# A change to a kernel

A Trainium2 kernel in raw Bass. Each change is traced through the code before it is run; then its result is given, and at the end why.

## The inputs

The reference program's inputs, by name, type and shape:

~~~text
L0_attn_x: float32 [4, 512, 256]
L0_attn_W_K: float32 [16, 128, 256]
L0_attn_W_Q: float32 [16, 128, 256]
L0_attn_W_V: float32 [16, 128, 256]
L0_attn_W_O: float32 [256, 2048]
L0_ffn_down_w: float32 [256, 128]
L0_ffn_down_b: float32 [128]
L0_ffn_up_w: float32 [128, 256]
L0_ffn_up_b: float32 [256]
L0_ffn_router_w: float32 [256, 8]
L0_ffn_router_b: float32 [8]
L0_ffn_shared_w1: float32 [128, 128]
L0_ffn_shared_b1: float32 [128]
L0_ffn_shared_w2: float32 [128, 128]
L0_ffn_shared_b2: float32 [128]
L0_ffn_core_w: float32 [256, 256]
L0_ffn_core_b: float32 [256]
L0_ffn_e0_w1: float32 [128, 128]
L0_ffn_e0_b1: float32 [128]
L0_ffn_e0_w2: float32 [128, 128]
L0_ffn_e0_b2: float32 [128]
L0_ffn_e1_w1: float32 [128, 256]
L0_ffn_e1_b1: float32 [256]
L0_ffn_e1_w2: float32 [256, 128]
L0_ffn_e1_b2: float32 [128]
L0_ffn_e2_w1: float32 [128, 384]
L0_ffn_e2_b1: float32 [384]
L0_ffn_e2_w2: float32 [384, 128]
L0_ffn_e2_b2: float32 [128]
L0_ffn_e3_w1: float32 [128, 512]
L0_ffn_e3_b1: float32 [512]
L0_ffn_e3_w2: float32 [512, 128]
L0_ffn_e3_b2: float32 [128]
L0_ffn_e4_w1: float32 [128, 128]
L0_ffn_e4_b1: float32 [128]
L0_ffn_e4_w2: float32 [128, 128]
L0_ffn_e4_b2: float32 [128]
L0_ffn_e5_w1: float32 [128, 256]
L0_ffn_e5_b1: float32 [256]
L0_ffn_e5_w2: float32 [256, 128]
L0_ffn_e5_b2: float32 [128]
L0_ffn_e6_w1: float32 [128, 384]
L0_ffn_e6_b1: float32 [384]
L0_ffn_e6_w2: float32 [384, 128]
L0_ffn_e6_b2: float32 [128]
L0_ffn_e7_w1: float32 [128, 512]
L0_ffn_e7_b1: float32 [512]
L0_ffn_e7_w2: float32 [512, 128]
L0_ffn_e7_b2: float32 [128]
L0_c: float32 [4, 256]
L0_wmod: float32 [256, 1536]
~~~

## The kernel

This version passes the check below. Parts that the changes do not touch are left out, as marked.

~~~python
from contextlib import ExitStack
import concourse.bass as bass
from concourse import mybir
F32 = mybir.dt.float32
F32R = mybir.dt.float32r
U32 = mybir.dt.uint32
ALU = mybir.AluOpType
ACT = mybir.ActivationFunctionType
AX = mybir.AxisListType
B, S, D, H, DH = 4, 512, 256, 16, 128
NU = B * H
NG = 4
HID = [128, 256, 384, 512, 128, 256, 384, 512]
NC = sum(HID) // 128
ORDER = [3, 2, 0, 1, 4, 5, 6, 7]
PLACE = [n for n, e in enumerate(ORDER) for _ in range(HID[e] // 128)]
LAG = 4
FIRST_ACC = 6
EULER = 2.718281828459045
WARM = 60, 16, 12
INV = 1.0 / float(DH) ** 0.5
BIG = 3.0e38
F_W1, F_DOWN, F_CORE, F_SH1, F_SH2, F_UP, F_RT = 0, 2560, 2816, 3328, 3456, 3584, 3840
F_END = 3856
W2_END = NC * 128
C_ID, C_MASK, C_EXM, C_IOTA, C_COST, C_RB, C_ONE, C_END = 0, 128, 640, 800, 808, 816, 824, 832
B_DOWN, B_SH1, B_B1, B_SH2, B_END = 0, 1, 2, 22, 23
P_OFF = [0, 128, 384, 768]
S_AT = [(1, 0), (2, 256), (1, 128), (0, 0)]
S_ORDER = [(1, [0, 2]), (0, [3]), (2, [1])]
T_BLK = [(0, 4), (4, 3), (8, 2), (7, 1)]
def unit(u):
    return u // 16, (u % 16) // 4, u % 4
# ... lines 34 to 36 left out
    def put(where, i, *events):
        where.setdefault(i, []).extend(events)
# ... lines 39 to 68 left out
        for ev in events:
# ... lines 70 to 73 left out
        def add(*events):
            for ev in events:
                plan.append(ev)
                if steps and ev[0] in ("S", "q", "wo", "z", "v"):
                    plan.extend(steps.pop(0))
# ... lines 79 to 95 left out
    def put(t, j, *events):
        at.setdefault((t, j), []).extend(events)
    def router(b, steps, weights):
        first, exps, rest = steps
        put(*first, ("r", b))
        put(first[0], first[1] + 1, ("rs", b, 1), ("rs", b, 2))
        for c in range(4):
            put(exps[0], exps[1] + c, ("rp", b, c))
        for k, j in enumerate(rest[1], 3):
            put(rest[0], j, ("rs", b, k))
        put(*weights, ("wt", b))
# ... lines 107 to 166 left out
def EXP_OF(n):
    t, j = divmod(n, NC + 1)
    return t, (0 if j == 0 else 1 + PLACE[j - 1])
MISC = {"h": True, "q": True, "k": True, "v": True, "z": True, "wo": False, "h2": True, "r": False,
        "dn": True, "up": False, "wt": False, "D": False, "mg": False, "ms": False, "dt": False}
BY_V = (0, 1, 21, 22)
ACT_NM = ((0, 1), (1, 0), (1, 1), (6, 0), (6, 1), (7, 0), (7, 1))
NB_AT = {0: 1, 1: 2, 6: 3, 7: 4}
OWN = [("acc", B - 1, 8)]
def build(nc, x, ct, wmod, wat, wfa, wfb, cst, bcol, b2, ub, cb, out, scr, scw):
# ... lines 177 to 179 left out
    for n, ev in enumerate(plan):
        if ev[0] in MISC:
# ... lines 182 to 195 left out
    with ExitStack() as ctx:
        def sb(name, cols, dt=F32, parts=128):
            return ctx.enter_context(nc.sbuf_tensor(name, [parts, cols], dt))
        def sem(name):
            return ctx.enter_context(nc.semaphore(name))
        hh, hl = sb("hh", 4096, F32R), sb("hl", 4096, F32R)
        W = [sb("W0", 8192, F32R), sb("W1", 8192, F32R)]
        X = sb("X", 4096)
# ... lines 204 to 215 left out
        sm = sb("sm", 4)
        nb = sb("nb", 4)
        ri = sb("ri", 4)
        wg = sb("wg", 128)
        rt = sb("rt", 256)
        ebase = sb("ebase", 32)
        ru = sb("ru", 32, U32)
        g0 = sb("g0", 20 + 160)
        sb("spare", 8)
        Dz = sb("Dz", 128, mybir.dt.bfloat16)
        Dm = sb("Dm", 128, F32R, parts=96)
        g0z = sb("g0z", 320, F32R)
        with ExitStack() as att:
            def sa(name, cols, dt=F32):
                return att.enter_context(nc.sbuf_tensor(name, [128, cols], dt))
            qk = sa("qk", 2048, F32R)
            PB = sa("PB", 1280)
            pt0 = sa("pth0", 1280, F32R), sa("ptl0", 1280, F32R)
            vh, vl = sa("vh", 2048, F32R), sa("vl", 2048, F32R)
            pt1 = sa("pth1", 1280, F32R), sa("ptl1", 1280, F32R)
            pth, ptl = [pt0[0], pt1[0]], [pt0[1], pt1[1]]
            zt = sa("zt", 2048, F32R)
        ur = sb("ur", 2048, F32R)
        Gr = sb("Gr", 4096, F32R)
        G4h = sb("G4h", 512, F32R)
        gob = sb("gob", 256)
        ol, oh = sb("ol", 512, F32R), sb("oh", 512, F32R)
        wgw, G4l = sb("wgw", 512, F32R), sb("G4l", 512, F32R)
        prod = sb("prod", 1024)
        gxh, gxl = sb("gxh", 2048, F32R), sb("gxl", 2048, F32R)
        PS = [ctx.enter_context(nc.psum_tensor(f"S{n}", [128, 512], F32)) for n in range(3)]
        PT = [ctx.enter_context(nc.psum_tensor(f"T{n}", [128, 512], F32)) for n in range(2)]
        M = [ctx.enter_context(nc.psum_tensor(f"M{n}", [128, 512], F32)) for n in range(3)]
        HID_AT = PS + M[2:]
        ident = cc[:, C_ID:C_ID + 128]
        Yt = gab[:, 1024:2304]
        mask = cc[:, C_MASK:C_MASK + 512]
# ... lines 253 to 260 left out
        s_pt = [sem("s_pt0"), sem("s_pt1")]
        s_ph, s_pl, s_pv = sem("s_ph"), sem("s_pl"), sem("s_pv")
        s_v, s_a, s_mh = sem("s_v"), sem("s_a"), sem("s_mh")
        s_ve, s_r0, s_xn = sem("s_ve"), sem("s_r0"), sem("s_xn")
# ... lines 265 to 276 left out
        s_fin, s_out = sem("s_fin"), sem("s_out")
        def bank(ev):
            return (M + PT)[bank_no[ev]]
        def hi_done(eng, n):
            eng.wait_ge(s_w1, 1) if n == 1 else eng.wait_ge(s_wh, n + (n == 0))
        def lo_done(eng, n):
            if n in BY_V:
                eng.wait_ge(s_wd, 1 + BY_V.index(n))
            else:
                eng.wait_ge(s_wl, n - 1)
        def hT(b, k):
            s = slice(b * 1024 + k * 512, b * 1024 + k * 512 + 512)
            return hh[:, s], hl[:, s]
        def hTc(b, k, c):
            s = slice(b * 1024 + k * 512 + c * 128, b * 1024 + k * 512 + c * 128 + 128)
            return hh[:, s], hl[:, s]
        def wt(slot, at, n):
            return W[slot][:, at:at + n], W[slot][:, 4096 + at:4096 + at + n]
        def z_half(u, c2):
            e = u % 2
            return 2 * e + c2 if u // 2 % 2 == 0 else e + 2 * c2
        def zs(u):
            if u == NU - 2:
                both = ur[:, 1024:2048].rearrange("p (s a n) -> p s a n", s=2, a=2)
                return both[:, :, 0], both[:, :, 1]
            n, m = z_half(u, 0), z_half(u, 1)
            both = zt[:].rearrange("p (s a n) -> p s a n", s=4, a=2)[:, n:m + 1:m - n]
            return both[:, :, 0], both[:, :, 1]
        def zc(u, c2, c):
            if u == NU - 2:
                o = 1024 + c2 * 512 + 128 * c
                return ur[:, o:o + 128], ur[:, o + 256:o + 384]
            o = z_half(u, c2) * 512 + 128 * c
            return zt[:, o:o + 128], zt[:, o + 256:o + 384]
        def P_blocks(i, j0, n):
            a = P_OFF[i] + 128 * j0
            return PB[:, a:a + 128 * n].rearrange("p (j s c) -> p j c s", s=32, c=4)
        def Y_blocks(k, n):
            return Yt.rearrange("p (c k r) -> p k c r", c=4, k=10)[:, k:k + 3 * n - 2:3]
        def pt_block(t, j):
            k, n = T_BLK[j]
            return t[:].rearrange("p (b k r) -> p k b r", b=4, k=10)[:, k:k + n]
        def u_at(t):
            o = (t % 2) * 1024
            return ur[:, o:o + 512], ur[:, o + 512:o + 1024]
        def gx_at(t, k):
            o = (t % 2) * 1024 + k * 512
            return gxh[:, o:o + 512], gxl[:, o:o + 512]
        def acc_at(t):
            return stage[:, 1024 + (t % 2) * 512:1536 + (t % 2) * 512]
        def Gs(n):
            k = (n + 2) % 5
            if k == 4:
                return G4h[:], G4l[:]
            return Gr[:, k * 1024:k * 1024 + 512], Gr[:, k * 1024 + 512:k * 1024 + 1024]
        def wb_at(i):
            o = (i % 4 > 1) * 512
            return (gab if i % 4 in (0, 3) else tmp)[:, o:o + 512]
        def wT(t):
            return rows_r[0:96, (t % 2) * 512:512 + (t % 2) * 512]
        def wF(t):
            return fb[0:8, 0:512]
        def xn_at(ev):
            return stage[:, 0:1024] if ev[:2] in (("h2", 2), ("h2", 3)) else tmp[:]
        def lane(pair, a, n):
            return pair[0][:, a:a + n], pair[1][:, a:a + n]
        def piece(n):
            if n < 16:
                return wat[n // 4][:, (n % 4) * 1024:(n % 4) * 1024 + 1024], (n // 4) % 2, (n % 4) * 1024, 1024
            if n < 20:
                a = (n - 16) * 1024
                w = min(1024, F_END - a)
                return wfa[:, a:a + w], 0, a, w
            a = (n - 20) * 1024
            w = min(1024, W2_END - a)
            return wfb[:, a:a + w], 1, a, w
        def piece_after(n):
            if n < 8:
                return None
            if n < 20:
                return ("wo", 8 * (n // 4) - 9, 1)
            return (("q", NU - 1), ("k", NU - 1), ("v", NU // 2 - 1, 1))[n - 20]
        tmp_read = [use[("h", b, 1)] + 1 for b in range(B)] + [use[("h2", b, 1)] + 1 for b in range(B)]
        block = ctx.enter_context(nc.Block())
        @block.sync
        def _(sp):
            def load(n):
                src, _, _, w = piece(n)
                sp.dma_start(stage[:, (n % 2) * 1024:(n % 2) * 1024 + w], src).then_inc(s_st[n % 2], 16)
            def load_x(b):
                sp.dma_start(X[:, b * 1024:b * 1024 + 1024], x[:, b * 1024:b * 1024 + 1024]).then_inc(s_x[b], 16)
# ... lines 368 to 376 left out
            for ev in plan:
# ... lines 378 to 389 left out
                elif ev[0] == "wl":
                    i = ev[1]
                    sp.wait_ge(s_ws[i // 8], 16)
                    if i in (0, 3):
                        sp.wait_ge(me, use[("wo", NU // 2 - 5 + 4 * (i == 3), 1)] + 1)
                    elif i < 3:
                        sp.wait_ge(mf, use[("h2", 1, 1)] + 1)
# ... lines 397 to 400 left out
                elif ev[0] == "tr":
# ... lines 402 to 405 left out
                    for b in range(4):
                        src = Yt[32 * b:32 * b + 32, :].rearrange("p (c n) -> p c n", c=4)
                        sp.dma_start(ptl[u % 2][:, 320 * b:320 * b + 320].bitcast(F32), src).then_inc(s_pt[u % 2], 16)
                elif ev == ("z", NU - 1):
                    sp.wait_ge(s_gd, 32)
                    sp.wait_ge(s_pt[1], 64 * (NU // 2))
                    flat = scr[1].rearrange("(o b) n -> o (b n)", o=1)
                    sp.dma_start(gab[:, 1024:2048], flat.broadcast_to([128, 1024])).then_inc(s_gb, 16)
# ... lines 414 to 420 left out
        def _(pool):
# ... lines 422 to 430 left out
            for ev in plan:
                if ev[0] == "st" and ev[2] == 3:
                    if ln_no == 0:
                        pool.wait_ge(s_mh, 2)
# ... lines 435 to 437 left out
                if ev[0] == "mg":
                    rg, g1, g2 = fb[0:4, 0:512], gab[0:4, 0:512], gab[0:4, 512:1024]
                    pool.wait_ge(s_ob, 2)
                    pool.wait_ge(me, use[ev] + 1)
                    pool.tensor_scalar(g2, rg, 0.0, 0.5, ALU.is_ge, ALU.subtract).then_inc(s_gr, 1)
                    pool.wait_ge(s_gr, 1)
                    pool.tensor_tensor(g1, rg, g2, ALU.mult).then_inc(s_gr, 1)
# ... lines 445 to 451 left out
                if ev[0] == "mh":
                    pool.wait_ge(s_gd, 32)
                    flat = scr[0].rearrange("(o b) n -> o (b n)", o=1)
                    pool.dma_start(gab[:, 0:1024], flat.broadcast_to([128, 1024])).then_inc(s_g, 16)
                if ev[0] == "acc" and ev[2] > 0 and ev not in OWN:
                    _, t, e = ev
                    i = 8 * t + e - 1
                    pool.wait_ge(s_ac, acc_no[(t, e)] + 1)
                    pool.wait_ge(s_pa, i) if i else None
                    pool.tensor_tensor(acc_at(t), acc_at(t), prod[:, (i % 2) * 512:(i % 2) * 512 + 512],
                                       ALU.add).then_inc(s_pa, 1)
                if ev[0] == "rp" or ev[0] == "rs" and ev[2] == 9:
                    pool.wait_ge(s_rt, 15 * ev[1] + (3 if ev[0] == "rp" else 10))
                    if ev[0] == "rp":
                        w, dst, src = 8, rt[:, 64 + 8 * ev[2]:72 + 8 * ev[2]], rt[:, 32 + 8 * ev[2]:40 + 8 * ev[2]]
                    else:
                        w, dst, src = 4, rt[:, 168:172], rt[:, 160:164]
                    pool.tensor_tensor(dst, ebase[:, 0:w], src, ALU.pow).then_inc(s_le, 1)
                if ev == ("wh", 1):
                    _, slot, a, w = piece(1)
                    pool.wait_ge(s_st[1], 16)
                    pool.tensor_copy(wt(slot, a, w)[0], stage[:, 1024:2048]).then_inc(s_w1, 1)
                if ev[0] == "wh" and ev[1] not in BY_V:
                    n = ev[1]
                    _, slot, a, w = piece(n)
                    hi, lo = wt(slot, a, w)
                    hi_done(pool, n)
                    pool.tensor_tensor(lo, stage[:, (n % 2) * 1024:(n % 2) * 1024 + w], hi.bitcast(F32),
                                       ALU.subtract).then_inc(s_wl, 1)
                if ev[0] == "wx" or ev[0] == "wo" and ("wx",) + ev[1:] not in plan:
                    _, p, c2 = ev
                    a = unit(2 * p)[1] * 1024 + c2 * 512
                    pool.wait_ge(me, use[("wo", p, c2)] + 1)
                    if p:
                        pool.wait_ge(s_y, 2 * p + c2 - 1)
                    pool.tensor_tensor(X[:, a:a + 512], X[:, a:a + 512], fb[:, c2 * 512:c2 * 512 + 512],
                                       ALU.add).then_inc(s_y, 1)
                if ev[0] == "pt":
                    u = ev[1]
                    for c in range(0 if u == NU - 2 else 2):
                        s = slice(640 * c, 640 * c + 640)
                        pool.wait_ge(s_ph, 2 * u + c + 1)
                        pool.tensor_tensor(ptl[u % 2][:, s], ptl[u % 2][:, s].bitcast(F32),
                                           pth[u % 2][:, s].bitcast(F32), ALU.subtract).then_inc(s_pl, 1)
                if ev[0] == "hs":
                    _, t, k = ev
                    pool.wait_ge(me, use[("h2", t, 1)] + 1)
                    pool.wait_ge(mf, use[("h2", 3, 1)] + 1)
                    a, l = hT(t, k)
                    pool.wait_ge(s_xg, 2 * t + k)
                    pool.tensor_tensor(stage[:, 0:512], a.bitcast(F32), l.bitcast(F32), ALU.add).then_inc(s_hs, 1)
                if ev[0] == "xb":
                    t = ev[1]
                    g = gab[:, 1024 + t * 256:1280 + t * 256]
                    if t:
                        pool.wait_ge(s_xb, 2 * t)
                    pool.wait_ge(s_xn, 2 * (B + t) + 2)
                    pool.wait_ge(s_gb, 16)
                    pool.tensor_tensor(gob[:], oub[:], g, ALU.mult).then_inc(s_xb, 1)
                    pool.wait_ge(s_xb, 2 * t + 1)
                    y = X[:, t * 1024:t * 1024 + 1024].rearrange("p (a n) -> p a n", a=4)
                    gg = gob[:].rearrange("p (a n) -> p a n", a=1)
                    pool.tensor_tensor(y, y, gg.broadcast_to([128, 4, 256]), ALU.add).then_inc(s_xb, 1)
                if ev[0] == "up" and ev[1] < B - 1:
                    _, t, c = ev
                    y = X[:, t * 1024 + c * 512:t * 1024 + c * 512 + 512]
# ... lines 518 to 521 left out
        def _(act):
            act.dma_start(sil[:, 0:8], ct).then_inc(s_ct, 16)
            def exps(u, ns):
                for n in ns:
                    bk, chunks = S_ORDER[n]
                    act.wait_ge(s_M, 3 * u + n + 1)
                    if u > 0 and n == 0:
                        act.wait_ge(s_ty, u)
                    for i in chunks:
                        w = 128 * (i + 1)
                        a = S_AT[i][1]
                        ins = act.activation(PB[:, P_OFF[i]:P_OFF[i] + w], PS[bk][:, a:a + w], ACT.Exp,
                                             bias=nb[:, i:i + 1], scale=-1.0, accum_out=sm[:, i:i + 1])
                    ins.then_inc(s_E, 1)
            for ev in plan:
# ... lines 537 to 540 left out
                elif kind == "b1":
                    act.wait_ge(s_bc, 16)
                    act.activation(g0[:, 0:20], bc[:, B_B1:B_B1 + 20], ACT.Gelu).then_inc(s_g0, 1)
                elif kind == "wh" and ev[1] != 1:
                    n = ev[1]
                    _, slot, a, w = piece(n)
                    act.wait_ge(s_st[n % 2], 16 * (n // 2 + 1))
                    if piece_after(n):
                        act.wait_ge(mf, use[piece_after(n)] + 1)
                    act.copy(wt(slot, a, w)[0], stage[:, (n % 2) * 1024:(n % 2) * 1024 + w]).then_inc(s_wh, 1)
                elif kind == "nm" and ev[1:] in ACT_NM:
                    _, n, k = ev
                    b = n % B
                    dst = stage if n >= 6 else tmp
                    act.wait_ge(s_nb, NB_AT[n])
                    if n == 6:
                        act.wait_ge(s_wd, 1 + BY_V.index(22))
                    elif n and k == 0:
                        act.wait_ge(mf, tmp_read[n - 1])
                    for c in (2 * k, 2 * k + 1):
                        s = slice(b * 1024 + 256 * c, b * 1024 + 256 * c + 256)
                        ins = act.activation(dst[:, 256 * c:256 * c + 256], X[:, s], ACT.Identity,
                                             bias=rs[:, 8 + c:9 + c], scale=rs[:, 4 + c:5 + c])
                    ins.then_inc(s_xn, 1)
                elif kind in ("h", "h2"):
# ... lines 566 to 569 left out
                        act.wait_ge(s_mc, 1)
                    bias = modt[:, o + 4 * k + b:o + 4 * k + b + 1]
                    scale = modt[:, o + 8 + 4 * k + b:o + 9 + 4 * k + b]
                    act.activation(hT(b, k)[0], bank(ev)[:], ACT.Identity, bias=bias, scale=scale).then_inc(mh, 1)
                    act.activation(bank(ev)[:], bank(ev)[:], ACT.Identity, bias=bias, scale=scale).then_inc(s_v, 1)
                elif kind == "norm":
                    u = ev[1]
                    act.wait_ge(s_ri, u + 1)
                    for i in (1, 0, 2, 3):
                        p = PB[:, P_OFF[i]:P_OFF[i] + 128 * (i + 1)]
                        act.activation(p, p, ACT.Copy, scale=ri[:, i:i + 1]).then_inc(s_P3, 1)
                elif kind in ("q", "k", "v", "z"):
                    act.wait_ge(mf, use[ev] + 1)
                    if kind == "q":
                        dst = qk[:, 0:512]
                    elif kind == "k":
                        dst = qk[:, 1024:1536]
                    elif kind == "v":
                        o = (ev[1] % 2) * 1024 + ev[2] * 512
                        dst = vh[:, o:o + 512]
                    else:
                        dst = zs(ev[1])[0]
                    src = bank(ev)[:].rearrange("p (s n) -> p s n", s=2) if kind == "z" else bank(ev)[:]
                    act.copy(dst, src).then_inc(mh, 1)
                    if kind == "q" and ev[1] >= 2:
                        exps(ev[1] - 1, [1, 2])
                elif kind == "ex" or kind == "S" and ev[1] < NU - 1:
                    u = ev[1]
                    exps(u, [0] if 1 <= u < NU - 1 else [0, 1, 2])
                elif kind == "ra":
                    act.wait_ge(s_rt, 3)
                    act.activation(rt[:, 64:96], rt[:, 32:64], ACT.Exp).then_inc(s_ra, 1)
                elif kind == "pt":
                    u = ev[1]
                    act.wait_ge(s_pt[u % 2], 64 * (u // 2 + 1))
                    for c in range(2):
                        s = slice(640 * c, 640 * c + 640)
                        act.copy(pth[u % 2][:, s], ptl[u % 2][:, s].bitcast(F32)).then_inc(s_ph, 1)
                elif kind == "dn":
                    t = ev[1]
                    act.wait_ge(mf, use[ev] + 1)
                    if t:
                        act.wait_ge(me, use[("dn", t - 1)] + 1)
                    act.activation(u_at(t)[0], bank(ev)[:], ACT.Gelu,
                                   bias=bc[:, B_DOWN:B_DOWN + 1]).then_inc(mh, 1)
                    act.activation(bank(ev)[:], bank(ev)[:], ACT.Gelu,
                                   bias=bc[:, B_DOWN:B_DOWN + 1]).then_inc(s_v, 1)
                elif kind == "gx":
                    _, t, k = ev
                    act.wait_ge(s_xl, 2 * t + k)
                    if t >= 2:
                        act.wait_ge(mf, use[("up", t - 2, 1)] + 1)
                    act.wait_ge(s_hs, 2 * t + k + 1)
                    act.activation(stage[:, 512:1024], stage[:, 0:512], ACT.Gelu).then_inc(s_v, 1)
                    act.activation(gx_at(t, k)[0], stage[:, 0:512], ACT.Gelu).then_inc(s_xg, 1)
                elif kind == "w1":
# ... lines 626 to 628 left out
                    if n == 3:
                        act.wait_ge(s_ty, NU)
                    act.wait_ge(s_f1, n + 1)
                    act.activation(Gs(n)[0], HID_AT[n % 4][:], ACT.Gelu, bias=bias).then_inc(s_gh, 1)
                    act.activation(HID_AT[n % 4][:], HID_AT[n % 4][:], ACT.Gelu, bias=bias).then_inc(s_v, 1)
        @block.tensor
        def _(pe):
            def mm3(o, lhs, rhs, start, stop, **kw):
                pe.matmul(o, lhs[0], rhs[0], start=start, stop=False, **kw)
                pe.matmul(o, lhs[0], rhs[1], start=False, stop=False, **kw)
                return pe.matmul(o, lhs[1], rhs[0], start=False, stop=stop, **kw)
            pe.wait_ge(s_z, 1)
            def warm(n):
                for _ in range(n):
                    pe.matmul(PT[0][:, 0:128], Dz[:], Dz[:], start=True, stop=True)
            warm(WARM[0])
            ln_no = 0
            for ev in plan:
                kind = ev[0]
                if kind in MISC:
                    m = use[ev]
                    o = bank(ev)
                    if used_before[ev] and kind != "dt":
                        pe.wait_ge(me, use[used_before[ev]] + 1)
                if kind == "mod":
# ... lines 654 to 688 left out
                elif kind in ("q", "k"):
# ... lines 690 to 695 left out
                    for k in range(2):
                        if k and h == 0:
                            pe.wait_ge(me, use[("h", b, 1)] + 1)
                        ins = mm3(o[:], wt(g % 2, a + 512 * k, 128), hT(b, k), k == 0, k == 1)
                    ins.then_inc(mf, 1)
                elif kind == "v":
                    _, p, c2 = ev
                    g, b, h = unit(2 * p)
                    lo_done(pe, 4 * g + 2)
                    for c in range(2):
                        for k in range(2):
                            ins = mm3(o[:, 256 * c:256 * c + 256], hTc(b, k, 2 * c2 + c),
                                      wt(g % 2, 2048 + 512 * k + 128 * h, 256), k == 0, k == 1)
                    ins.then_inc(mf, 1)
                elif kind == "S":
                    u = ev[1]
                    pe.wait_ge(me, use[("k", u)] + 1)
                    if u == 0:
                        pe.wait_ge(s_mc, 1)
                    q = (qk[:, 0:512], qk[:, 512:1024])
                    kk = (qk[:, 1024:1536], qk[:, 1536:2048])
                    for n, (bk, chunks) in enumerate(S_ORDER):
                        if u > 0:
                            pe.wait_ge(s_E, 3 * u - 3 + n + 1)
                        for i in chunks:
                            a, w = S_AT[i][1], 128 * (i + 1)
                            ins = mm3(PS[bk][:, a:a + w], lane(q, 128 * i, 128), lane(kk, 0, w), True, True)
                        ins.then_inc(s_S, 1)
                elif kind == "z":
                    u = ev[1]
                    h = u % 4
                    pe.wait_ge(me, use[("v", u // 2, 1)] + 1)
                    va = (u // 2 % 2) * 1024 + (u % 2) * 128
                    if u == NU - 2:
                        pe.wait_ge(s_pv, 2)
                    else:
                        pe.wait_ge(s_pl, 2 * u + 2 - 2 * (u > NU - 2))
                    for j in range(4):
                        ins = mm3(o[:, 128 * j:512], (vh[:, va + 256 * j:va + 256 * j + 128],
                                                      vl[:, va + 256 * j:va + 256 * j + 128]),
                                  (pt_block(pth[u % 2], j), pt_block(ptl[u % 2], j)), j == 0, j == 3)
                    ins.then_inc(mf, 1)
                elif kind == "wo":
                    _, p, c2 = ev
                    g = unit(2 * p)[0]
                    pe.wait_ge(me, use[("z", 2 * p + 1)] + 1)
                    lo_done(pe, 4 * g + 3)
                    for c in range(2):
                        for n in range(2):
                            h = (2 * p + n) % 4
                            ins = mm3(o[:, 256 * c:256 * c + 256], zc(2 * p + n, c2, c),
                                      wt(g % 2, 3072 + 256 * h, 256), n == 0, n == 1)
                    ins.then_inc(mf, 1)
                elif kind == "r":
                    b = ev[1]
                    lo_done(pe, 19)
                    pe.wait_ge(me, use[("h2", b, 1)] + 1)
                    both = W[0][:].rearrange("p (a n) -> p a n", a=2)
                    for c in range(4):
                        oo = o[:, 16 * c:16 * c + 16].rearrange("p (a n) -> p a n", a=2)
                        for k in range(2):
                            l, w = hTc(b, k, c), both[:, :, F_RT + 8 * k:F_RT + 8 * k + 8]
                            pe.matmul(oo, l[0], w, start=(k == 0), stop=False)
                            ins = pe.matmul(oo, l[1], w, start=False, stop=(k == 1))
                    ins.then_inc(mf, 1)
                elif kind == "dn":
# ... lines 762 to 764 left out
                    for k in range(2):
                        ins = mm3(o[:], wt(0, F_DOWN + 128 * k, 128), hT(t, k), k == 0, k == 1)
                    ins.then_inc(mf, 1)
                elif kind == "w1":
# ... lines 769 to 776 left out
                    else:
                        pe.wait_ge(s_E, 3 * NU)
                    a = F_SH1 if j == 0 else F_W1 + 128 * (j - 1)
                    mm3(HID_AT[n % 4][:], wt(0, a, 128), u_at(t), True, True).then_inc(s_f1, 1)
                elif kind == "w2":
                    n = ev[1]
                    t, j = divmod(n, NC + 1)
                    X_ = acc_no[EXP_OF(n)]
                    first, last = first_chunk[EXP_OF(n)] == n, last_chunk[EXP_OF(n)] == n
                    pe.wait_ge(s_gl, n + 1)
                    if t == 0 and j and (j - 1) % 8 == 0:
                        lo_done(pe, 20 + (j - 1) // 8)
                    if first:
                        pe.wait_ge(s_ac, X_ - 1) if X_ >= 2 else pe.wait_ge(me, use[last_of[3 + X_]] + 1)
                    w = wt(0, F_SH2, 128) if j == 0 else wt(1, 128 * (j - 1), 128)
                    ins = mm3(PT[X_ % 2][:], w, Gs(n), first, last)
                    if last:
                        ins.then_inc(s_o, 1)
                elif kind == "dta":
                    o = bank(("dt",))
                    if ev[1] == 0:
                        lo_done(pe, 22)
# ... lines 799 to 821 left out
                elif kind == "ug":
                    _, t, c2 = ev
                    o = bank(("up", t, c2))
                    pe.wait_ge(me, use[used_before[("up", t, c2)]] + 1)
                    pe.wait_ge(s_xl, 2 * t + 2)
                    for c in range(2):
# ... lines 828 to 831 left out
                elif kind == "up":
                    _, t, c2 = ev
                    pe.wait_ge(s_xl, 2 * t + 2)
                    for c in range(2):
                        cx = 2 * c2 + c
                        oo = o[:, 256 * c:256 * c + 256]
                        for k in range(2 if t < B - 1 else 0):
                            mm3(oo, lane(gx_at(t, k), 128 * cx, 128), wt(0, F_CORE + 256 * k, 256), k == 0, False)
                        pe.wait_ge(s_oc, t + 1 + (c2 if t == B - 1 else 0))
                        ins = mm3(oo, lane((oh, ol), 128 * cx, 128), wt(0, F_UP, 256), False, c == 1 or t < B - 1)
                    ins.then_inc(mf, 1)
        @block.vector
        def _(v):
            chain = [0]
            s_l = ctx.enter_context(nc.semaphore("s_l"))
            def link(ins):
                chain[0] += 1
                ins.then_inc(s_l, 1)
                v.wait_ge(s_l, chain[0])
            def bcast(ap, shape):
                return ap.broadcast_to(shape)
            def per(ap):
                return bcast(ap.rearrange("p (a n) -> p a n", n=1), [128, 4, 8])
# ... lines 855 to 914 left out
            def silu():
                v.wait_ge(s_ct, 16)
                v.wait_ge(s_sil, 1)
                link(v.tensor_scalar(sil[:, 16:24], sil[:, 8:16], 1.0, None, ALU.add))
                link(v.reciprocal(sil[:, 16:24], sil[:, 16:24]))
                v.tensor_tensor(sil[:, 16:24], sil[:, 16:24], sil[:, 0:8], ALU.mult).then_inc(s_sil, 1)
            xv = 0
            for ev in plan:
# ... lines 923 to 929 left out
                elif kind == "mg":
# ... lines 931 to 934 left out
                    v.wait_ge(mf, use[ev] + 1)
                    v.tensor_copy(fb[0:4, 0:512], bank(ev)[0:4, :]).then_inc(me, 1)
                elif kind == "ms":
                    v.wait_ge(mf, use[ev] + 1)
                    v.tensor_copy(modt[:, 16:24], bank(ev)[:, 0:8])
                    v.tensor_scalar(modt[:, 24:32], bank(ev)[:, 8:16], 1.0, None, ALU.add).then_inc(me, 1)
                elif kind == "wh" and ev[1] in BY_V:
                    n = ev[1]
                    _, slot, a, w = piece(n)
                    hi, lo = wt(slot, a, w)
                    hi_done(v, n)
                    v.tensor_tensor(lo, stage[:, (n % 2) * 1024:(n % 2) * 1024 + w], hi.bitcast(F32), ALU.subtract)\
                     .then_inc(s_wd, 1)
                elif kind == "silu":
                    silu()
                elif kind == "st":
                    _, n, k = ev
                    b = n % B
                    if k == 0:
# ... lines 954 to 957 left out
                        if n:
                            v.wait_ge(s_xn, 2 * n)
                    if n == 0 and k == 1:
                        v.wait_ge(s_xh, 16)
                    if k < 2:
# ... lines 963 to 973 left out
                elif kind == "nb":
                    n = ev[1]
                    v.wait_ge(s_r0, n + 1)
                    v.scalar_tensor_tensor(out=rs[:, 8:12], in0=mv[:, 0:8:2], scalar=-1.0, in1=rs[:, 4:8],
                                           op0=ALU.mult, op1=ALU.mult).then_inc(s_nb, 1)
                elif kind == "nm" and ev[1:] not in ACT_NM:
                    _, n, k = ev
                    b = n % B
                    dst = tmp[:]
                    if n:
                        v.wait_ge(mf, tmp_read[n - 1])
                    v.wait_ge(s_r0, n + 1)
                    for c in (2 * k, 2 * k + 1):
                        ins = v.tensor_scalar(dst[:, 256 * c:256 * c + 256],
                                              X[:, b * 1024 + 256 * c:b * 1024 + 256 * c + 256],
                                              mv[:, 2 * c:2 * c + 1], rs[:, 4 + c:5 + c], ALU.subtract, ALU.mult)
                    ins.then_inc(s_xn, 1)
                elif kind in ("h", "h2"):
                    _, b, k = ev
                    hi, lo = hT(b, k)
                    xv += 1
                    v.wait_ge(mh, rd[ev] + 1)
                    v.wait_ge(s_v, xv)
                    v.tensor_tensor(lo, bank(ev)[:], hi.bitcast(F32), ALU.subtract).then_inc(me, 1)
                elif kind in ("q", "k", "v", "z"):
                    v.wait_ge(mh, rd[ev] + 1)
                    if kind == "q":
                        hi, lo = qk[:, 0:512], qk[:, 512:1024]
                    elif kind == "k":
                        hi, lo = qk[:, 1024:1536], qk[:, 1536:2048]
                    elif kind == "v":
                        o = (ev[1] % 2) * 1024 + ev[2] * 512
                        s = slice(o, o + 512)
                        hi, lo = vh[:, s], vl[:, s]
                    else:
                        hi, lo = zs(ev[1])
                    src = bank(ev)[:].rearrange("p (s n) -> p s n", s=2) if kind == "z" else bank(ev)[:]
                    v.tensor_tensor(lo, src, hi.bitcast(F32), ALU.subtract).then_inc(me, 1)
                elif kind == "S":
                    u = ev[1]
                    if u > 0:
                        v.wait_ge(s_E, 3 * u)
                    else:
                        v.wait_ge(s_c, 16)
                    for n, (bk, chunks) in enumerate(S_ORDER):
                        v.wait_ge(s_S, 3 * u + n + 1)
                        for i in chunks:
                            a, w = S_AT[i][1], 128 * (i + 1)
                            ins = v.tensor_tensor_reduce(PS[bk][:, a:a + w], PS[bk][:, a:a + w],
                                                         mask[:, 512 - w:512], -INV, BIG, ALU.add, ALU.min,
                                                         nb[:, i:i + 1])
                        ins.then_inc(s_M, 1)
                elif kind == "ri":
                    u = ev[1]
                    v.wait_ge(s_E, 3 * u + 3)
                    if u:
                        v.wait_ge(s_P3, 4 * u)
                    v.reciprocal(ri[:], sm[:]).then_inc(s_ri, 1)
                elif kind == "ty":
                    u = ev[1]
                    if u:
                        v.wait_ge(s_pt[(u - 1) % 2], 64 * ((u - 1) // 2 + 1))
                    for n, i in enumerate((1, 0, 2)):
                        v.wait_ge(s_P3, 4 * u + n + 1)
                        v.transpose(Y_blocks(i, i + 1), P_blocks(i, 0, i + 1))
                    v.wait_ge(s_P3, 4 * u + 4)
                    v.transpose(Y_blocks(3, 3), P_blocks(3, 0, 3))
                    v.transpose(Y_blocks(7, 1), P_blocks(3, 3, 1)).then_inc(s_ty, 1)
                elif ev == ("pt", NU - 2):
                    for c in range(2):
                        s = slice(640 * c, 640 * c + 640)
                        v.wait_ge(s_ph, 2 * NU - 3 + c)
                        v.tensor_tensor(ptl[0][:, s], ptl[0][:, s].bitcast(F32), pth[0][:, s].bitcast(F32),
                                        ALU.subtract).then_inc(s_pv, 1)
                elif kind == "wo":
                    _, p, c2 = ev
                    b = unit(2 * p)[1]
                    v.wait_ge(mf, use[ev] + 1)
                    if p:
                        v.wait_ge(s_y, 2 * p + c2 - 1)
                    if p == 0:
                        v.wait_ge(s_g, 16)
                    if p == NU // 2 - 1:
                        v.wait_ge(s_ws[0], 16)
                    ga = gab[:, b * 256:b * 256 + 256].rearrange("p (a n) -> p a n", a=1)
                    v.tensor_tensor(fb[:, c2 * 512:c2 * 512 + 512].rearrange("p (a n) -> p a n", a=2),
                                    bank(ev)[:].rearrange("p (a n) -> p a n", a=2), bcast(ga, [128, 2, 256]),
                                    ALU.mult).then_inc(me, 1)
                elif kind in ("r", "rs"):
                    b, k = ev[1], (0 if kind == "r" else ev[2])
                    if (b, k) == (0, 10):
                        v.tensor_scalar(wgw[:, 0:384], cc[:, 0:384], 0.0, None, ALU.mult)
# ... lines 1066 to 1070 left out
                elif kind == "d0":
# ... lines 1072 to 1082 left out
                    else:
                        v.wait_ge(s_d0, 2)
                        v.tensor_tensor(z3[:, :, 8:16], gz, z3[:, :, 0:8].bitcast(F32), ALU.subtract).then_inc(s_gz, 1)
                elif kind == "dta" and ev[1] == 2:
                    o = bank(("dt",))
                    v.wait_ge(s_dt, 1)
                    dx = bx[32:48, :]
                    link(v.tensor_copy(dx, o[0:16, 0:128]))
                    v.tensor_tensor(dx, o[0:16, 128:256], dx, ALU.add).then_inc(s_dc, 1)
                elif kind == "dt":
                    o = bank(ev)
                    v.wait_ge(mf, use[ev] + 1)
                    link(v.tensor_copy(Dm[0:8, :], o[0:8, 256:384]))
                    v.tensor_copy(Dm[64:72, :], o[0:8, 256:384])
                    v.tensor_tensor(Dm[32:40, :], o[0:8, 256:384], Dm[0:8, :].bitcast(F32), ALU.subtract).then_inc(me, 1)
                elif kind == "wt":
                    v.wait_ge(mf, use[ev] + 1)
                    if ev[1] == 0:
                        v.wait_ge(s_y, 2 * (NU // 2 - 2) + 1)
                    else:
                        v.wait_ge(s_ws[ev[1] - 1], 16)
                    if ev[1] >= 2:
                        v.wait_ge(mf, use[("D", ev[1] - 2)] + 1)
                        v.wait_ge(s_fin, 2 * ev[1] - 3)
                    o = bank(ev)
                    link(v.tensor_copy(wT(ev[1]), o[0:96, :]))
                    v.tensor_tensor(wF(ev[1]), o[0:8, :], wT(ev[1])[64:72, :].bitcast(F32), ALU.add).then_inc(me, 1)
                elif kind == "D":
                    t = ev[1]
                    if t == 0:
                        v.wait_ge(s_pa, 8)
                        v.wait_ge(mf, use[ev] + 1)
                        v.tensor_tensor(acc_at(t), acc_at(t), bank(ev)[:], ALU.add).then_inc(me, 1)
                    else:
                        v.wait_ge(mf, use[ev] + 1)
                        if t >= 2:
                            v.wait_ge(s_oc, t - 1)
                        v.tensor_scalar(acc_at(t), bank(ev)[:], bc[:, B_SH2:B_SH2 + 1], None, ALU.add).then_inc(me, 1)
                elif kind == "acc" and ev not in OWN:
                    _, t, e = ev
# ... lines 1123 to 1154 left out
                elif kind == "o":
# ... lines 1156 to 1161 left out
                    link(v.tensor_copy(oh[:], acc_at(t)))
                    v.tensor_tensor(ol[:], acc_at(t), oh[:].bitcast(F32), ALU.subtract).then_inc(s_oc, 1)
                elif kind == "dn":
                    v.wait_ge(mh, rd[ev] + 1)
                    xv += 1
                    v.wait_ge(s_v, xv)
                    hi, lo = u_at(ev[1])
                    v.tensor_tensor(lo, bank(ev)[:], hi.bitcast(F32), ALU.subtract).then_inc(me, 1)
                elif kind == "gx":
                    _, t, k = ev
# ... lines 1172 to 1174 left out
                    hi, lo = gx_at(t, k)
                    v.tensor_tensor(lo, stage[:, 512:1024], hi.bitcast(F32), ALU.subtract).then_inc(s_xl, 1)
                elif kind == "w1":
                    n = ev[1]
# ... lines 1179 to 1181 left out
                    hi, lo = Gs(n)
                    v.tensor_tensor(lo, HID_AT[n % 4][:], hi.bitcast(F32), ALU.subtract).then_inc(s_gl, 1)
                elif kind == "up":
                    _, t, c2 = ev
# ... lines 1186 to 1188 left out
                    if t:
                        v.wait_ge(s_fin, 2 * t - 1 + c2)
                    elif c2 == 0:
                        v.wait_ge(s_gb, 16)
# ... lines 1193 to 1202 left out
def kernel(**inputs):
# ... lines 1204 to 1206 left out
    A = {k: np.asarray(v) for k, v in inputs.items()}
    f = "L0_ffn_"
    def rowsplit(w):
        k = w.shape[0] // 128
        return w.reshape(k, 128, -1).transpose(1, 0, 2).reshape(128, -1)
    def perhead(w):
        return w.reshape(4, 4, 128, 2, 128).transpose(0, 4, 3, 1, 2).reshape(4, 128, 1024)
# ... lines 1214 to 1231 left out
    cst[32:48, C_ONE:C_ONE + 8] = np.tile(np.eye(8), (2, 1))
# ... lines 1233 to 1235 left out
    ins = {
        "x": rowsplit(A["L0_attn_x"].reshape(2048, 256)),
        "ct": rowsplit(np.ascontiguousarray(A["L0_c"].T)),
        "wmod": np.concatenate([rowsplit(wm[:, 0:512]), rowsplit(wm[:, 512:])], 1),
        "wat": wat, "wfa": wfa, "wfb": wfb, "cst": cst, "bcol": bcol, "b2": b2,
        "ub": A[f + "up_b"][None], "cb": A[f + "core_b"][None],
# ... lines 1242 to 1244 left out
    for name, a in ins.items():
        arrays["in_" + name] = np.ascontiguousarray(a)
        aps[name] = nc.dram_tensor("in_" + name, a.shape, F32, kind="ExternalInput").ap()
    out = nc.dram_tensor("out_0", (128, 4096), F32, kind="ExternalOutput").ap()
    scr = nc.dram_tensor("scr", (2, 4, 256), F32, kind="Internal").ap()
    scw = nc.dram_tensor("scw", (8 * B, 512), F32, kind="Internal").ap()
# ... lines 1251 to 1255 left out
~~~

## The check

Each version is built for the chip and then run in the instruction-level simulator with its race detector on. The run must end, and the outputs must be finite and agree with the reference within bounds. A version can fail by a data race, a semaphore race, a deadlock, NaN or inf, wrong values, a read of memory that it has not written, or a refusal by the build. The simulator fills memory that was never written with NaN and refuses most reads of bytes that still belong to an earlier tile.

## Change 1, to the kernel above

~~~diff
--- before.py
+++ after.py
@@ -231,7 +231,7 @@
             qk = sa("qk", 2048, F32R)
             PB = sa("PB", 1280)
             pt0 = sa("pth0", 1280, F32R), sa("ptl0", 1280, F32R)
-            vh, vl = sa("vh", 2048, F32R), sa("vl", 2048, F32R)
+            vh, v3, vl = sa("vh", 1536, F32R), sa("v3", 512), sa("vl", 2048, F32R)
             pt1 = sa("pth1", 1280, F32R), sa("ptl1", 1280, F32R)
             pth, ptl = [pt0[0], pt1[0]], [pt0[1], pt1[1]]
             zt = sa("zt", 2048, F32R)
@@ -292,6 +292,9 @@
             return hh[:, s], hl[:, s]
         def wt(slot, at, n):
             return W[slot][:, at:at + n], W[slot][:, 4096 + at:4096 + at + n]
+        def v_at(p, c2):
+            o = (p % 2) * 768 + c2 * 512
+            return slice(o, o + 512 - 256 * c2)
         def z_half(u, c2):
             e = u % 2
             return 2 * e + c2 if u // 2 % 2 == 0 else e + 2 * c2
@@ -313,6 +316,9 @@
             return PB[:, a:a + 128 * n].rearrange("p (j s c) -> p j c s", s=32, c=4)
         def Y_blocks(k, n):
             return Yt.rearrange("p (c k r) -> p k c r", c=4, k=10)[:, k:k + 3 * n - 2:3]
+        def pt_part(t, c):
+            return t[:].rearrange("p (b n) -> p b n", b=4)[:, :, 0:224] if c == 0 else \
+                t[:].rearrange("p (b n) -> p b n", b=4)[:, :, 256:320]
         def pt_block(t, j):
             k, n = T_BLK[j]
             return t[:].rearrange("p (b k r) -> p k b r", b=4, k=10)[:, k:k + n]
@@ -488,11 +494,11 @@
                                        ALU.add).then_inc(s_y, 1)
                 if ev[0] == "pt":
                     u = ev[1]
+                    hi, lo = pth[u % 2], ptl[u % 2]
                     for c in range(0 if u == NU - 2 else 2):
-                        s = slice(640 * c, 640 * c + 640)
                         pool.wait_ge(s_ph, 2 * u + c + 1)
-                        pool.tensor_tensor(ptl[u % 2][:, s], ptl[u % 2][:, s].bitcast(F32),
-                                           pth[u % 2][:, s].bitcast(F32), ALU.subtract).then_inc(s_pl, 1)
+                        pool.tensor_tensor(pt_part(lo, c), pt_part(lo, c).bitcast(F32), pt_part(hi, c).bitcast(F32),
+                                           ALU.subtract).then_inc(s_pl, 1)
                 if ev[0] == "hs":
                     _, t, k = ev
                     pool.wait_ge(me, use[("h2", t, 1)] + 1)
@@ -585,11 +591,14 @@
                     elif kind == "k":
                         dst = qk[:, 1024:1536]
                     elif kind == "v":
-                        o = (ev[1] % 2) * 1024 + ev[2] * 512
-                        dst = vh[:, o:o + 512]
+                        dst = vh[:, v_at(ev[1], ev[2])]
                     else:
                         dst = zs(ev[1])[0]
                     src = bank(ev)[:].rearrange("p (s n) -> p s n", s=2) if kind == "z" else bank(ev)[:]
+                    if kind == "v" and ev[2] == 1:
+                        o = (ev[1] % 2) * 256
+                        act.copy(v3[:, o:o + 256], bank(ev)[:, 256:512])
+                        src = bank(ev)[:, 0:256]
                     act.copy(dst, src).then_inc(mh, 1)
                     if kind == "q" and ev[1] >= 2:
                         exps(ev[1] - 1, [1, 2])
@@ -603,8 +612,7 @@
                     u = ev[1]
                     act.wait_ge(s_pt[u % 2], 64 * (u // 2 + 1))
                     for c in range(2):
-                        s = slice(640 * c, 640 * c + 640)
-                        act.copy(pth[u % 2][:, s], ptl[u % 2][:, s].bitcast(F32)).then_inc(s_ph, 1)
+                        act.copy(pt_part(pth[u % 2], c), pt_part(ptl[u % 2], c).bitcast(F32)).then_inc(s_ph, 1)
                 elif kind == "dn":
                     t = ev[1]
                     act.wait_ge(mf, use[ev] + 1)
@@ -725,15 +733,20 @@
                     u = ev[1]
                     h = u % 4
                     pe.wait_ge(me, use[("v", u // 2, 1)] + 1)
-                    va = (u // 2 % 2) * 1024 + (u % 2) * 128
-                    if u == NU - 2:
-                        pe.wait_ge(s_pv, 2)
-                    else:
-                        pe.wait_ge(s_pl, 2 * u + 2 - 2 * (u > NU - 2))
-                    for j in range(4):
-                        ins = mm3(o[:, 128 * j:512], (vh[:, va + 256 * j:va + 256 * j + 128],
-                                                      vl[:, va + 256 * j:va + 256 * j + 128]),
-                                  (pt_block(pth[u % 2], j), pt_block(ptl[u % 2], j)), j == 0, j == 3)
+                    va = (u // 2 % 2) * 768 + (u % 2) * 128
+                    va3 = (u // 2 % 2) * 256 + (u % 2) * 128
+                    for c in range(2):
+                        if u == NU - 2:
+                            pe.wait_ge(s_pv, c + 1)
+                        else:
+                            pe.wait_ge(s_pl, 2 * u + 1 + c - 2 * (u > NU - 2))
+                        if c == 1:
+                            pe.matmul(o[:, 384:512], v3[:, va3:va3 + 128], pt_block(ptl[u % 2], 3).bitcast(F32),
+                                      start=False, stop=False)
+                        for j in ((0, 1), (2,))[c]:
+                            ins = mm3(o[:, 128 * j:512], (vh[:, va + 256 * j:va + 256 * j + 128],
+                                                          vl[:, va + 256 * j:va + 256 * j + 128]),
+                                      (pt_block(pth[u % 2], j), pt_block(ptl[u % 2], j)), j == 0, j == 2)
                     ins.then_inc(mf, 1)
                 elif kind == "wo":
                     _, p, c2 = ev
@@ -1002,12 +1015,13 @@
                     elif kind == "k":
                         hi, lo = qk[:, 1024:1536], qk[:, 1536:2048]
                     elif kind == "v":
-                        o = (ev[1] % 2) * 1024 + ev[2] * 512
-                        s = slice(o, o + 512)
+                        s = v_at(ev[1], ev[2])
                         hi, lo = vh[:, s], vl[:, s]
                     else:
                         hi, lo = zs(ev[1])
                     src = bank(ev)[:].rearrange("p (s n) -> p s n", s=2) if kind == "z" else bank(ev)[:]
+                    if kind == "v" and ev[2] == 1:
+                        src = bank(ev)[:, 0:256]
                     v.tensor_tensor(lo, src, hi.bitcast(F32), ALU.subtract).then_inc(me, 1)
                 elif kind == "S":
                     u = ev[1]
@@ -1041,10 +1055,9 @@
                     v.transpose(Y_blocks(7, 1), P_blocks(3, 3, 1)).then_inc(s_ty, 1)
                 elif ev == ("pt", NU - 2):
                     for c in range(2):
-                        s = slice(640 * c, 640 * c + 640)
                         v.wait_ge(s_ph, 2 * NU - 3 + c)
-                        v.tensor_tensor(ptl[0][:, s], ptl[0][:, s].bitcast(F32), pth[0][:, s].bitcast(F32),
-                                        ALU.subtract).then_inc(s_pv, 1)
+                        v.tensor_tensor(pt_part(ptl[0], c), pt_part(ptl[0], c).bitcast(F32),
+                                        pt_part(pth[0], c).bitcast(F32), ALU.subtract).then_inc(s_pv, 1)
                 elif kind == "wo":
                     _, p, c2 = ev
                     b = unit(2 * p)[1]
~~~

### Trace

1. The diff, hunk by hunk.
- Allocation: `vh` shrinks from 2048 to 1536 columns, `v3` (512, F32) is new, `vl` stays at 2048.
- `v_at(p, c2)`: slot stride 768, lengths 512 and 256.
- `pt_part`: columns 0:224 or 256:320 of each 320-column group.
- Pool, ACT and DVE `pt`: they use `pt_part`; `s_ph`, `s_pl`, `s_pv` keep their counts.
- ACT `v`, c2 = 1: bank columns 256:512 go to `v3`, columns 0:256 to `vh`.
- PE `z`: split waits, one F32 matmul for block 3, and mm3 for j = 0, 1, 2.
- DVE `v`: the lo part uses `v_at`, with a 256-column source when c2 = 1.

2. Do the P parts cover what z reads? `T_BLK` gives j=0 k 0..3 (columns 0:128), j=1 k 4..6 (128:224), j=2 k 8,9 (256:320) and j=3 k 7 (224:256). Part 0 holds j=0,1 and part 1 holds j=2. Block 3 is neither copied to `pth` nor subtracted in `ptl`, so `ptl` keeps raw P there. `Y_blocks(7, 1)` puts P rows of chunk 3, keys 3, at k=7. The new matmul reads exactly that, so the indexing is right.

3. V indexing. For p=0, c2=0 writes 0:512 and c2=1 writes 512:768. For p=1 the ranges are 768:1280 and 1280:1536, the end of `vh`. PE has `va` = 768+128 at u=63; j=2 reads 1408:1536, in bounds. `v3` slot 1 is 256:512, and u=63 reads 384:512. Chunk 3 is bank columns 256:512 of c2=1, which matches.

4. Is the new matmul legal, and is its flag right? Both operands are F32, stationary [128,128] and moving [128,1,4,32], output 128 columns in one bank. In the c=0 pass, j=0 has start=True over `o[:, 0:512]`, so the bits are set before the start=False matmul at 384:512 adds. j=2 carries stop. PSUM rules as the Trainium skill's PSUM page gives them are kept.

5. Semaphore counts. u=0 waits `s_pl` 1 then 2. u=30 waits 61 then 62. Pool skips u=62, so u=63 gives 2·63+1+0−2 = 125 then 126, while Pool has made 124 before it: correct. u=62 waits `s_pv` 1 then 2, and DVE waits `s_ph` 125 and 126, which are ACT's counts for u=62. No deadlock is seen.

6. Who orders the raw block for PE? The DMA raises `s_pt`, ACT waits `64 * (u // 2 + 1)` and raises `s_ph`, Pool or DVE raises `s_pl` or `s_pv`, and PE waits on that before block 3. The `v3` copy has no increment, but the next ACT copy raises `mh`; the Trainium skill's PSUM page states that the ScalarE queue is strict FIFO, and the pattern is one increment on the last of a run. DVE then raises `me` and PE waits on `("v", u // 2, 1)`. Overwriting `v3` waits on `mf` of a later `v` matmul, as `vh` does. This closes from the printed lines, given that the left-out plan puts `z` of a pair ahead of the later `v` on PE.

7. The total is unchanged, 1536+512 = 2048. But `att` closes after `zt`, and `ur` and the later buffers reuse its space. Which bytes share? Offsets in 4-byte columns from the start of `qk`:
- attention: `qk` 0, `PB` 2048, `pth0` 3328, `ptl0` 4608, `vh` 5888:7424, `v3` 7424:7936, `vl` 7936:9984, `pth1` 9984, `ptl1` 11264, `zt` 12544.
- later: `ur` 0, `Gr` 2048:6144, `G4h` 6144:6656, `gob` 6656:6912, `ol` 6912:7424, `oh` 7424:7936, `wgw` 7936:8448, `G4l` 8448:8960, `prod` 8960:9984, `gxh` 9984.

8. Slot 1 serves the last pair p=31, read by z(62) and z(63). Before the change slot 1 was `vh` 6912:7936 (`ol`, `oh`) and `vl` 8960:9984 (`prod`). Now slot 1 is `vh` 6656:7424 (`gob`, `ol`), `v3` 7680:7936 (`oh`), and `vl` 7936+768 = 8704 up to 9472. So `G4l` (to 8960) and `gob` now overlap live slot 1, where they used to overlap only slot 0, dead after z(61).

9. When is `G4l` written? `Gs(2)` has k=4, so DVE's `w1` for n=2 writes `G4l`, including 8704:8960. z(63) reads `vl` 896:1024, that is 8832:8960, at j=0. Does anything keep w1(2) behind z(63)? ACT's w1 has `if n == 3: act.wait_ge(s_ty, NU)`, protecting `Gs(3)`, which lies on `PB`. If w1(3) followed z(63), that wait would be implied by the chain s_ty, s_pt, s_ph, s_pl, z. PE's `pe.wait_ge(s_E, 3 * NU)` in w1 would be implied likewise. Both waits point to the first w1 steps running between z(62) and z(63): n=0 lies on `pth0`/`ptl0`, n=1 on `ptl0` and `vh` slot 0, and n=2 on slot 0, all free by then in the old layout.

10. Does that give a race or ordered wrong data? The visible chain for the lo write is `s_f1`, ACT's `s_gh`/`s_v`, then DVE; none of it waits on `mf` of z(63). In the other direction, z(63) waits on `me` of v(31,1) and on `s_pl`, whose chain passes through ty(63) on DVE. If w1(2) comes after ty(63) on DVE, nothing orders write and read. If before, the write is ordered ahead and the low part of V is replaced by small numbers, a slight error. DVE lines 1179-1181 and the plan are left out, so the exact place stays unseen.

11. `gob` as a second case. Pool's `xb` at t=0 waits `s_xn` 10 and `s_gb` 16, then writes 6656:6912, which is `vh` slot 1, key chunk 0. `s_gb` comes from a DMA that SP issues after `s_pt[1]` reaches 64·32, which precedes the completion of z(63). An earlier Pool wait, such as one on `me` of wo(31), could cover this, and the place of `xb` in the plan is left out. The same kind of overlap as that of `G4l`.

12. `wgw` at 7936:8448 lies on `vl` slot 0, as before. `G4h` at 6144:6656 ends exactly where `vh` slot 1 starts. `prod` is first used for accumulation after w2 and still overlaps slot 1, as it did. `oh` overlaps `v3` where it overlapped `vh` slot 1. No new exposure here.

13. Weighing. Arithmetic, counts, flags and sizes hold. The new slot stride of 768 moves the last pair's V under `G4l` and `gob`, and the early hidden-layer writes appear to be placed before z(63) with no wait on it. The likeliest first failure is an unordered write of `G4l` (or `gob`) against z(63)'s read. Small wrong values, or a pass if the hidden plan orders both, remain possible.

Verdict before the run: it fails with a data race (chance of passing: 32 in 100).

### Result

The version read memory that it had not written, or went out of bounds.

~~~text
RuntimeError: Attempt to read data for sbuf tensor vl (id: 42) accessed memory that's potentially conflicting with
  - G4l (line 198, 
~~~

## Trying a fix

Steps 8 and 9 found this. The message names `vl` and `G4l`: shared columns 8704:8960, from stride 768 in `v_at` and `va`. It is cut after "line 198". Step 11's `gob` has the same slip in `vh`. Slot 1 must return to its old columns.

~~~diff
--- before.py
+++ after.py
@@ -232,5 +232,5 @@
             PB = sa("PB", 1280)
             pt0 = sa("pth0", 1280, F32R), sa("ptl0", 1280, F32R)
-            vh, v3, vl = sa("vh", 1536, F32R), sa("v3", 512), sa("vl", 2048, F32R)
+            vh, v3, vl = sa("vh", 1792, F32R), sa("v3", 512), sa("vl", 1792, F32R)
             pt1 = sa("pth1", 1280, F32R), sa("ptl1", 1280, F32R)
             pth, ptl = [pt0[0], pt1[0]], [pt0[1], pt1[1]]
@@ -294,5 +294,5 @@
             return W[slot][:, at:at + n], W[slot][:, 4096 + at:4096 + at + n]
         def v_at(p, c2):
-            o = (p % 2) * 768 + c2 * 512
+            o = (p % 2) * 1024 + c2 * 512
             return slice(o, o + 512 - 256 * c2)
         def z_half(u, c2):
@@ -597,5 +597,5 @@
                     src = bank(ev)[:].rearrange("p (s n) -> p s n", s=2) if kind == "z" else bank(ev)[:]
                     if kind == "v" and ev[2] == 1:
-                        o = (ev[1] % 2) * 256
+                        o = (1 - ev[1] % 2) * 256
                         act.copy(v3[:, o:o + 256], bank(ev)[:, 256:512])
                         src = bank(ev)[:, 0:256]
@@ -734,6 +734,6 @@
                     h = u % 4
                     pe.wait_ge(me, use[("v", u // 2, 1)] + 1)
-                    va = (u // 2 % 2) * 768 + (u % 2) * 128
-                    va3 = (u // 2 % 2) * 256 + (u % 2) * 128
+                    va = (u // 2 % 2) * 1024 + (u % 2) * 128
+                    va3 = (1 - u // 2 % 2) * 256 + (u % 2) * 128
                     for c in range(2):
                         if u == NU - 2:
~~~

Slot 1 becomes `vh` 6912:7680, `v3` 7680:7936 and `vl` 9216:9984, all inside its old columns under `ol`, `oh` and `prod`. Slot 0, with `v3` at 7936:8192, also stays inside its old columns. The total remains 4096, and the last slices end at 1792. Swapping the `v3` slots in only one place would make `z` read the wrong slot, so writer and reader both change. The main remaining risk is a fault in the split waits or the F32 matmul that the first failure hid. Chance of passing: 86 in 100.

The patched version passed the check.

The run confirms the new slot layout and the swapped `v3` slots in writer and reader; nothing was run on a chip. The patch cures the fault by placement and adds no wait. It keeps the split waits and the F32 matmul, and gives up only the tight packing, since `vh` and `vl` each leave 256 columns unused between slots. No run tested the `gob` part alone. The printed code shows no other place to mend.

## Why change 1 failed

The rule that decides comes from the check: most reads are refused where their bytes belong at that time to another tensor; an overlap in layout alone is not refused, since `prod` lies on slot 1 of `vl` in the version that passes. Before the change, a stride of 1024 kept the last pair's low part of V past `G4l`; that placement was the protection, as no printed wait orders DVE's w1 for n=2 after z(63).

A chip would be harmed too. Where the write lands before the read, hidden-layer remainders replace the low part of V for key chunk 0. The size of the error is not run.

The trace in hindsight. Steps 7 to 9 found the real overlap, and their numbers recount correctly. The wrong turn is in step 10 and the weighing. Step 10 says "If before, the write is ordered ahead and the low part of V is replaced by small numbers, a slight error". It assumed that an ordered overwrite would surface only as values. The check "refuses most reads of bytes that still belong to an earlier tile", and the message shows that reused SBUF is guarded in this reverse case as well.

Step 9's evidence leaned towards a write that lands before the read: `if n == 3: act.wait_ge(s_ty, NU)` would be superfluous if w1(3) followed z(63), and the step for n=2 comes earlier still. Whether it also precedes ty(63) on DVE is in lines left out. Step 10 also goes too far with "nothing orders write and read": PE's `w2` for n=2 waits on `s_gl` 3, which DVE raises with that write, so if it stands before z(63) the write is ordered ahead of the read wherever ty(63) stands. Its place is in the left-out plan too.

Step 6 leans on strict FIFO to close the `v3` copy. The Trainium skill's PSUM page gives queue order there; completion order is an inference from it. The `gob` overlap of step 11 was real in layout. In the patched version `gob` lies in the unused columns between the two slots of `vh`.

To carry over. When a double-buffered tensor is resized inside a region that later tensors reuse, recompute in bytes which later tensor lies on the last live slot. In this simulator, an overwrite through a later tensor that lands before the read can be reported as a refused read, and not as a race or wrong values.
